# A change to a kernel

A Trainium2 kernel in raw Bass. Each change is traced through the code before it is run; then its result is given, and at the end why.

## The inputs

The reference program's inputs, by name, type and shape:

~~~text
x: float32 [32, 64, 512]
ctx_4096: float32 [32, 64, 512]
g_xattn: float32 [2]
g_ffn: float32 [2]
L0_xattn_Wq: float32 [64, 64]
L0_xattn_bq: float32 [64]
L0_xattn_Wk: float32 [64, 64]
L0_xattn_bk: float32 [64]
L0_xattn_Wv: float32 [64, 64]
L0_xattn_bv: float32 [64]
L0_xattn_Wo: float32 [64, 64]
L0_xattn_bo: float32 [64]
L0_ffn_gate_w: float32 [16, 512]
L0_ffn_w_gate_up: float32 [16, 256, 512]
L0_ffn_w_down: float32 [16, 512, 128]
L0_ffn_shared_w_gate_up: float32 [1024, 512]
L0_ffn_shared_w_down: float32 [512, 512]
L1_xattn_Wq: float32 [64, 64]
L1_xattn_bq: float32 [64]
L1_xattn_Wk: float32 [64, 64]
L1_xattn_bk: float32 [64]
L1_xattn_Wv: float32 [64, 64]
L1_xattn_bv: float32 [64]
L1_xattn_Wo: float32 [64, 64]
L1_xattn_bo: float32 [64]
L1_ffn_qweight: int32 [8, 512, 16]
L1_ffn_lut4: float32 [512, 16]
L1_ffn_lut8: float32 [512, 256]
L1_ffn_bias: float32 [512]
~~~

## The kernel

This version passes the check below. Parts that the changes do not touch are left out, as marked.

~~~python
from contextlib import ExitStack
import concourse.bass as bass
from concourse import mybir
P = 128
B, C, T = 32, 64, 512
TILES = B * C // P
TC = T // P
HEADS0, WINDOW = 8, 16
HD = C // HEADS0
GROUPS = 2 * HEADS0
LEFT = WINDOW // 2
PADDED = T + WINDOW - 1
HEADS1 = 8
LH = T // HEADS1
EXPERTS, EI, SI = 16, 128, 512
SLOT_TILES = 48
# ... lines 17 to 23 stand in the diff
WORK = 10750
ALU = mybir.AluOpType
ACT = mybir.ActivationFunctionType
AX = mybir.AxisListType
F32, F16, I32, U32 = mybir.dt.float32, mybir.dt.float16, mybir.dt.int32, mybir.dt.uint32
CT = 64
CHUNKS = T // CT
STEPS, ROUNDS = 8, 4
QK_STEPS = ((0, 0, 2, 0), (0, 2, 2, 2), (1, 0, 2, 4), (1, 2, 2, 6), (2, 0, 4, 8), (0, 0, 4, 12))
QK_OF_GROUP = 2, 4, 5, 6
SBANK, RBANK, PB_BANKS = 4, 6, 6
AV_SLOTS = (1, 0), (1, 1), (2, 0), (2, 1), (0, 0), (0, 1), (1, 0), (1, 1)
GW = 4
SLOT = GW * T
A_LINKS = 3
R_LINKS = 4
LATE_EXPERTS = 5
def later(i, first=1):
    return not (isinstance(i, int) and i < first)
def follows(i, n):
    return not (isinstance(i, int) and i + n >= TILES)
def build(nc, a):
    ctx = ExitStack()
    with ctx:
        def sb(name, shape, dt=F32):
            return ctx.enter_context(nc.sbuf_tensor(name, shape, dt))
        def sem(name):
            return ctx.enter_context(nc.semaphore(name))
        X = sb("X", [P, TILES, T])
# ... lines 53 to 60 left out
        veps = sb("veps", [P, 1])
        held = sb("held", [P, 1])
        rstd = sb("rstd", [P, 1])
# ... lines 64 to 69 stand in the diff
        slot_of = sb("slot_of", [P, TILES, 2], U32)
        cols = sb("cols", [P, 4], U32)
        w_exp = sb("w_exp", [P, EXPERTS, TC * 2 * EI + T])
        w_gu = w_exp[:, :, 0:TC * 2 * EI].rearrange("p e (k n) -> p e k n", k=TC)
        w_dn = w_exp[:, :, TC * 2 * EI:]
        work = sb("work", [P, WORK])
        ps = ctx.enter_context(nc.psum_tensor("ps", [P, 8, 512], F32))
        used = {}
        def carve(area, key, n):
            at = used.get(key, 0)
            used[key] = at + n
            assert used[key] <= area.shape[1], (key, used[key])
            return area[:, at:at + n]
# ... lines 83 to 85 left out
        w1 = lambda n: carve(work, 1, n)
        late = w_exp[:, EXPERTS - LATE_EXPERTS:, :].rearrange("p e n -> p (e n)")
        w1l = lambda n: carve(late, "1l", n)
        q = w1(T)
        k_pad = w1(PADDED + 1)
        v_pad = w1(PADDED + 1)
        diff = w1(WINDOW * CT)
# ... lines 93 to 102 stand in the diff
        ssum = w1(CT)
        srec = w1(CT)
        lg = w1(EXPERTS)
# ... lines 106 to 118 stand in the diff
        posi = w2(TILES * 2).bitcast(I32)
# ... lines 120 to 137 stand in the diff
        at_most = prod[0:1].rearrange("p i k e -> p (i k e)")
        e1 = w2(TILES)
        den = w2(TILES)
        lut = w2(4 * CODES).rearrange("p (o c) -> p o c", o=4)
# ... lines 142 to 149 stand in the diff
        act2 = [w2(EI) for _ in range(UNROLL)]
        act2T = [w2(EI) for _ in range(UNROLL)]
        ysb = [w2(T) for _ in range(UNROLL)]
# ... lines 153 to 159 stand in the diff
        assert used[2] <= WORK - 4 * T, used
        wlT = w3(4 * T).rearrange("p (k o) -> p k o", k=4)
        yg = [w3(T) for _ in range(2)]
        qT = w3(T)
        kT = w3(T)
        vv = [w3(T) for _ in range(2)]
# ... lines 166 to 178 left out
        y_rows = y_slots.rearrange("(r s) d -> r s d", s=SLOT_TILES)
        x_rows = a["x"].rearrange("b c t -> (b c) t")
        c_rows = a["ctx"].rearrange("b c t -> (b c) t")
        o_rows = a["out"].rearrange("b c t -> (b c) t")
        S = {}
        for name in """zeroed small_loaded layer1_loaded shared_loaded iota_done ident_done gates_done gbias_done x_loaded ctx_loaded
                experts_loaded stats_ready veps_ready rstd_ready a_normed b_normed normed
                late_loaded
                heads_done heads_turned spread_ready q_projected k_projected v_projected q_copied k_copied v_copied
# ... lines 188 to 194 stand in the diff
                qk3_ready v_done v3_copied prT_ready halves_ready half_mixed top_ready s3_done d_link d3_ready e3_done p3_ready pT_done av_done
                xh_ready wo3_done xo3_ready xf_turned xfT_ready y3_done out_ready out_stored""".split():
            S[name] = sem(name)
        for u in range(UNROLL):
# ... lines 199 to 203 left out
        def windows(t, start, n, step, width):
            return bass.AP(t.tensor, t.offset + start, [list(t.ap[0]), [step, n], [1, width]])
        def chunk_windows(t, start):
            return bass.AP(t.tensor, t.offset + start, [list(t.ap[0]), [CT, 4], [1, GW], [1, CT]])
        def spread_bank(m, c):
            return (SBANK + 4 * m + c) % PB_BANKS
# ... lines 210 to 215 stand in the diff
        @block.sync
        def _(sp):
            def load(dst, src, sm=s.small_loaded):
                sp.dma_start(dst, src).then_inc(sm, 16)
            load(X[:, 0, :], x_rows[0:P, :], s.x_loaded)
            load(ctx_t[:, :], c_rows[0:P, :], s.ctx_loaded)
            sp.wait_ge(s.zeroed, 1)
            for h in range(2):
                rows = slice(h * C, (h + 1) * C)
                load(w_att[rows, 0:4, rows], a["w_att0"])
            def load_x(i):
                sp.wait_ge(s.x_loaded, 16 * i)
                sp.dma_start(X[:, bass.ds(i, 1), :], x_rows[bass.ds(i * P, P), :]).then_inc(s.x_loaded, 16)
            def load_ctx(i):
                sp.wait_ge(s.v_projected, i)
                sp.dma_start(ctx_t[:, :], c_rows[bass.ds(i * P, P), :]).then_inc(s.ctx_loaded, 16)
            def load_expert(e, done=s.experts_loaded):
                sp.dma_start(w_exp[:, bass.ds(e, 1), 0:TC * 2 * EI], a["w_gu"][bass.ds(e * P, P), :]).then_inc(done, 16)
                sp.dma_start(w_exp[:, bass.ds(e, 1), TC * 2 * EI:], a["w_dn"][bass.ds(e * P, P), :]).then_inc(done, 16)
            def store_x2(i):
                sp.wait_ge(s.b_normed, i + 1)
                sp.dma_start(x2_rows[bass.ds(i * P, P), :], x2).then_inc(s.x2_stored, 16)
# ... lines 238 to 250 left out
            for h in range(2):
                rows = slice(h * C, (h + 1) * C)
                load(w_att[rows, 4:8, rows], a["w_att1"], s.layer1_loaded)
            turn(0, before=False)
            with sp.Fori(1, EXPERTS - LATE_EXPERTS) as i:
                turn(i)
            with sp.Fori(EXPERTS - LATE_EXPERTS, TILES - 2) as i:
                turn(i, expert=False)
            last = TILES - 1
# ... lines 260 to 272 stand in the diff
                    sp.dma_start(y_rows[:, bass.ds(UNROLL * it + u, 1), :], ysb[u]).then_inc(S_(f"y_stored{u}"), 16)
            for u in range(UNROLL):
                sp.wait_ge(S_(f"dn_done{u}"), TURNS)
            for h in range(2):
                for n, name in enumerate(["bq1", "bk1"]):
                    load(bqk[:, n, h * C:(h + 1) * C], a[name].partition_broadcast(P), s.const3_loaded)
            load(bias_ffn, a["bias"].partition_broadcast(P), s.const3_loaded)
            def out_tile(i):
                sp.wait_ge(s.out_ready, i + 1)
                sp.dma_start(o_rows[bass.ds(i * P, P), :], obuf).then_inc(s.out_stored, 16)
            def next_ctx(i):
                sp.wait_ge(s.v_done, i)
                sp.dma_start(ctx_t[:, :], c_rows[bass.ds(i * P, P), :]).then_inc(s.ctx_loaded, 16)
# ... lines 286 to 293 left out
            out_tile(last)
            sp.wait_ge(s.out_stored, 16 * TILES)
            sp.wait_ge(s.x2_stored, 16 * TILES)
        @block.gpsimd
        def _(pool):
# ... lines 299 to 302 left out
            pool.iota(iota16, pattern=[[1, EXPERTS]], base=0, channel_multiplier=0,
                      allow_small_or_imprecise_dtypes=True).then_inc(s.iota_done, 1)
            pool.memset(ident[:, :], 0.0).then_inc(s.ident_done, 1)
# ... lines 306 to 311 stand in the diff
                mine = heads[:, f, :, 16 * f:16 * (f + 1)]
                pool.memset(mine, 1.0).then_inc(s.heads_done, 1)
                pool.wait_ge(s.heads_done, 3 * f + 2)
                pool.affine_select(out=mine, in_=mine, compare_op=ALU.is_ge, fill=0.0, base=0,
                                   pattern=[[0, 4], [-HD, 16]], channel_multiplier=1).then_inc(s.heads_done, 1)
                pool.wait_ge(s.heads_done, 3 * f + 3)
                pool.affine_select(out=mine, in_=mine, compare_op=ALU.is_ge, fill=0.0, base=HD - 1,
                                   pattern=[[0, 4], [HD, 16]], channel_multiplier=-1).then_inc(s.heads_done, 1)
            def root():
                pool.wait_ge(s.stats_ready, 1)
                pool.sem_clear(s.stats_ready)
                pool.tensor_scalar(veps[:, :], mv[:, 1:2], EPS, None, ALU.add).then_inc(s.veps_ready, 1)
                pool.wait_ge(s.veps_ready, 1)
                pool.sem_clear(s.veps_ready)
                pool.tensor_tensor(rstd[:, :], veps[:, :], consts[:, 0:1], ALU.pow).then_inc(s.rstd_ready, 1)
            def add_ffn(i):
# ... lines 328 to 333 stand in the diff
                if after:
                    root()
# ... lines 336 to 341 stand in the diff
            with pool.Fori(2, TILES - 1) as i:
                turn(i)
            turn(TILES - 1, after=False)
            pool.wait_ge(s.w_done, STEPS * TILES)
            pool.memset(ones, 1.0).then_inc(s.tri_ready, 1)
            pool.memset(tri, 1.0).then_inc(s.tri_ready, 1)
            pool.iota(token, pattern=[[P, TILES]], base=0, channel_multiplier=1,
                      allow_small_or_imprecise_dtypes=True).then_inc(s.tri_ready, 1)
            pool.iota(slot_no, pattern=[[1, SLOT_TILES]], base=0, channel_multiplier=0,
                      allow_small_or_imprecise_dtypes=True).then_inc(s.tri_ready, 1)
            pool.iota(row_no, pattern=[[1, P]], base=0, channel_multiplier=0,
                      allow_small_or_imprecise_dtypes=True).then_inc(s.tri_ready, 1)
            pool.iota(codes, pattern=[[1, CODES]], base=0, channel_multiplier=0,
                      allow_small_or_imprecise_dtypes=True).then_inc(s.tri_ready, 1)
            pool.memset(low_bits.bitcast(mybir.dt.uint8), 1).then_inc(s.tri_ready, 1)
# ... lines 357 to 373 stand in the diff
                        pool.wait_ge(S_(f"gathered{u}"), 16 * it)
                        pool.wait_ge(S_(f"turned{u}"), it)
                    pool.tensor_copy(cols[:, u:u + 1], ids[:, bass.ds(UNROLL * it + u, 1)]).then_inc(S_(f"col_ready{u}"), 1)
                    pool.wait_ge(S_(f"col_ready{u}"), 1)
                    pool.sem_clear(S_(f"col_ready{u}"))
                    pool.indirect_dma_start(out=xg[u], out_offset=None, in_=x2_rows,
# ... lines 380 to 385 stand in the diff
                pool.wait_ge(S_(f"y_stored{u}"), 16 * (TURNS))
                pool.wait_ge(S_(f"dn_done{u}"), TURNS)
            def gather(i):
                for k in range(2):
                    gathered = (s.y1_gathered, s.y2_gathered)[k]
                    if later(i):
                        pool.wait_ge(gathered, 16 * i)
                        pool.wait_ge(s.xn_ready, i)
                    pool.tensor_copy(cols[:, k:k + 1], slot_of[:, bass.ds(i, 1), k]).then_inc(s.y_col, 1)
                    pool.wait_ge(s.y_col, 1)
                    pool.sem_clear(s.y_col)
                    pool.indirect_dma_start(out=yg[k], out_offset=None, in_=y_slots,
                                            in_offset=bass.IndirectOffsetOnAxis(ap=cols[:, k:k + 1], axis=0)
                                            ).then_inc(gathered, 16)
            def add_bias(i):
                pool.wait_ge(s.normed, i + 1)
                pool.tensor_tensor(X[:, bass.ds(i, 1), :], X[:, bass.ds(i, 1), :], bias_ffn.unsqueeze(1),
                                   ALU.add).then_inc(s.bias_added, 1)
# ... lines 404 to 425 left out
        def _(act_e):
# ... lines 427 to 443 left out
            def copy_v(i):
                sc.wait_ge(s.v_projected, i + 1)
# ... lines 446 to 464 left out
            def gate_ffn(i):
                sc.wait_ge(s.down_done, i + 1)
                if later(i):
                    sc.wait_ge(s.ffn_added, i)
                sc.activation(xffn, ps[:, 0, :], ACT.Copy, scale=gates[:, 2:3]).then_inc(s.xffn_ready, 1)
# ... lines 470 to 567 left out
        def _(dve):
# ... lines 569 to 588 left out
            def qk(i, n):
                slot, at, nw, w = QK_STEPS[n]
# ... lines 591 to 661 left out
            def top_experts(i):
                dve.wait_ge(s.top_ready, 1)
                dve.sem_clear(s.top_ready)
                dve.max_index(topi, top, lg).then_inc(s.r_link, 1)
                dve.tensor_tensor(margin[:, bass.ds(i, 1)], top[:, 1:2], top[:, 0:1], ALU.subtract).then_inc(s.r_link, 1)
            def expert_numbers(i):
                dve.wait_ge(s.r_link, R_LINKS * i + 2)
                dve.tensor_copy(topf, topi[:, 0:2]).then_inc(s.r_link, 1)
            def mark_experts(i):
                dve.wait_ge(s.r_link, R_LINKS * i + 3)
                for k in range(2):
                    dve.tensor_scalar(onehot[:, bass.ds(i, 1), k, :].squeeze(1), iota16, topf[:, k:k + 1], None,
                                      ALU.is_equal).then_inc(s.r_link if k else s.routed, 1)
            def gate_in(i):
                dve.wait_ge(s.tanh_done, i + 1)
                dve.scalar_tensor_tensor(th, th, 1.0, ps[:, 0, :], ALU.add, ALU.mult).then_inc(s.gated, 1)
            def up_in(i):
                dve.wait_ge(s.gated, i + 1)
                dve.wait_ge(s.u_done, i + 1)
                if later(i):
                    dve.wait_ge(s.down_done, i)
                dve.scalar_tensor_tensor(actT, th, 0.5, ps[:, 1, :], ALU.mult, ALU.mult).then_inc(s.act_ready, 1)
# ... lines 684 to 723 left out
            for n in range(2):
                dve.tensor_tensor(gbias[:, n:n + 1], bias_att[:, 4 * n + 3:4 * n + 4], gates[:, n:n + 1],
                                  ALU.mult).then_inc(s.gbias_done, 1)
            turn(0, before=False)
# ... lines 728 to 735 left out
            def link(ins):
                links[0] += 1
                ins.then_inc(s.c_link, 1)
# ... lines 739 to 762 stand in the diff
            src = ntile
            for n, d in enumerate((1, 2, 4, 8)):
                dst = cum[n % 2]
                dve.tensor_copy(dst[:, 0:d], src[:, 0:d])
# ... lines 767 to 789 stand in the diff
                am = at_most[:, 0:half * EXPERTS].rearrange("p (s e) -> p s e", e=EXPERTS)
                link(dve.tensor_tensor(am, first[0:1, :].unsqueeze(1).broadcast_to([1, half, EXPERTS]),
# ... lines 792 to 813 stand in the diff
                                               low_bits.broadcast_to([P, 4 * 4 * 16]),
                                               ALU.logical_shift_right, ALU.bitwise_and)
            link(ins)
            for b in range(1, 4):
                link(dve.scalar_tensor_tensor(bits[:, 0], bits[:, b], b, bits[:, 0],
                                              ALU.logical_shift_left, ALU.bitwise_or))
            link(dve.tensor_copy(code.rearrange("p o (w j n) -> p (o w) n j", j=4, n=8),
                                 bits[:, 0].rearrange("p m n -> p (m n)").bitcast(mybir.dt.uint8)
                                 .rearrange("p (m n j) -> p m n j", n=8, j=4)))
            def expert_turn(it):
                for u in range(UNROLL):
                    dve.wait_ge(S_(f"th2_done{u}"), it + 1)
                    dve.scalar_tensor_tensor(th2[u], th2[u], 1.0, ps[:, 2 + u, 0:EI], ALU.add, ALU.mult).then_inc(S_(f"act2_ready{u}"), 1)
                    dve.wait_ge(S_(f"act2_ready{u}"), 2 * it + 1)
                    dve.scalar_tensor_tensor(act2[u], th2[u], 0.5, ps[:, 2 + u, EI:2 * EI], ALU.mult, ALU.mult).then_inc(S_(f"act2_ready{u}"), 1)
                dve.wait_ge(s.added, it + 1)
                dve.scalar_tensor_tensor(picked, code, codes[:, bass.ds(it, 1)],
                                         lut[:, :, bass.ds(it, 1)].broadcast_to([P, 4, T]),
                                         ALU.is_equal, ALU.mult).then_inc(s.picked_ready, 1)
                dve.wait_ge(s.picked_ready, it + 1)
                dve.tensor_tensor(wl, wl, picked, ALU.add).then_inc(s.added, 1)
# ... lines 835 to 840 stand in the diff
                for k in range(2):
                    if k:
# ... lines 843 to 845 left out
                    dve.scalar_tensor_tensor(X[:, bass.ds(i, 1), :], yg[k].unsqueeze(1), comb[:, k, bass.ds(i, 1)],
                                             X[:, bass.ds(i, 1), :], ALU.mult, ALU.add).then_inc(s.half_mixed, 1)
# ... lines 848 to 851 left out
                normalise(row_tile(i), xn[:, :], s.xn_ready)
            def copy_qk(i, m):
                dve.wait_ge((s.q3_done, s.k3_done)[m], i + 1)
                dve.tensor_tensor((qT, kT)[m].rearrange("p (j o) -> p j o", j=TC),
                                  ps[:, 2 + m, :].rearrange("p (j o) -> p j o", j=TC),
                                  bqk[:, m, :].unsqueeze(1).broadcast_to([P, TC, P]), ALU.add).then_inc(s.qk3_ready, 1)
# ... lines 858 to 861 left out
            def finish(i):
# ... lines 863 to 866 left out
                dve.scalar_tensor_tensor(obuf.unsqueeze(1), ps[:, 7:8, :], gates[:, 3:4], X[:, bass.ds(i, 1), :],
                                         ALU.mult, ALU.add).then_inc(s.out_ready, 1)
            def residual3(i):
                dve.wait_ge(s.xo3_ready, i + 1)
                dve.tensor_tensor(X[:, bass.ds(i, 1), :], X[:, bass.ds(i, 1), :], xo[:, :].unsqueeze(1),
                                  ALU.add).then_inc(s.x1_ready, 1)
# ... lines 873 to 880 left out
            def turn3(i):
                dve.wait_ge(s.s3_done, i + 1)
                dve.tensor_reduce(m3, s3v, AX.X, ALU.max).then_inc(s.d_link, 1)
# ... lines 884 to 888 left out
                dve.tensor_reduce(s3, d3v, AX.X, ALU.add).then_inc(s.d_link, 1)
# ... lines 890 to 892 left out
                dve.tensor_tensor(d3v, d3v, per_head(r3), ALU.mult).then_inc(s.p3_ready, 1)
# ... lines 894 to 917 left out
        def _(pe):
            def mm(out, lhsT, rhs, start=True, stop=True, **kw):
                return pe.matmul(out, lhsT, rhs, start=start, stop=stop, **kw)
            def turn4(out, src, done):
                for j in range(4):
                    ins = pe.transpose(out[:, j * P:(j + 1) * P], src[:, j * P:(j + 1) * P], ident[:, :])
# ... lines 924 to 936 left out
            def scores(i, g):
# ... lines 938 to 941 left out
                for f in range(2):
                    for c in range(4):
                        at = (2 * c + f) * CT
                        ins = mm(ps[32 * c:32 * (c + 1), SBANK + g // 2, g % 2 * GW * CT:(g % 2 + 1) * GW * CT],
                                 heads[:, f, 0, :], slot[:, :, at:at + CT], f == 0, f == 1)
                ins.then_inc(s.d_done, 1)
            def spread_round(m):
                for f in range(2):
                    for c in range(4):
                        rows = slice(32 * c, 32 * (c + 1))
                        ins = mm(ps[:, spread_bank(m, c), f * GW * CT:(f + 1) * GW * CT], spread[rows, f, :],
                                 diff[rows, m * GW * CT:(m + 1) * GW * CT])
                ins.then_inc(s.bc_done, 1)
            def out_step(n):
                par = n % 2
                for w in range(GW):
                    for r in range(2):
                        rows = slice(r * C, (r + 1) * C)
                        to = r if w % 2 == 0 else 1 - r
                        ins = mm(ps[to * C:(to + 1) * C, RBANK + w % 2, par * 4 * CT:(par + 1) * 4 * CT],
                                 w_att[rows, 3, rows], half_slot(n)[rows, w * 4 * CT:(w + 1) * 4 * CT],
                                 n == 0 and w < 2, n == STEPS - 1 and w >= 2)
                ins.then_inc(s.w_done, 1)
# ... lines 965 to 981 left out
            def route(i):
                pe.wait_ge(s.x2T_ready, i + 1)
                for k in range(TC):
                    ins = mm(ps[:, 3, 0:EXPERTS], x2T[:, k * P:(k + 1) * P], w_router[:, k, :], k == 0, k == TC - 1)
                ins.then_inc(s.logits_done, 1)
            def gate_up(i, half, f):
                if f == 0 and half == 0 and later(i):
                    pe.wait_ge(s.xffn_ready, i)
                for k in range(TC):
                    at = half * SI + f * P
                    ins = mm(ps[:, half, f * P:(f + 1) * P], w_sgu[:, k, at:at + P], x2T[:, k * P:(k + 1) * P],
                             k == 0, k == TC - 1)
                if f == 3:
                    ins.then_inc(s.u_done if half else s.g_done, 1)
            def down(i, f):
                if f == 0:
                    pe.wait_ge(s.act_ready, i + 1)
                ins = mm(ps[:, 0, :], actT[:, f * P:(f + 1) * P], w_sdn[:, f, :], f == 0, f == 3)
                if f == 3:
                    ins.then_inc(s.down_done, 1)
# ... lines 1002 to 1036 left out
            turn(0, before2=False, before=False)
            pe.wait_ge(s.shared_loaded, 16 * 3)
            turn(1, before2=False)
            with pe.Fori(2, TILES - 1) as i:
                turn(i)
# ... lines 1042 to 1071 stand in the diff
                return pe.value_load(exp_id[0:1, bass.ds(UNROLL * it + u, 1)], min_val=0, max_val=EXPERTS - 1)
            def turn_xg(it, u):
                pe.wait_ge(S_(f"gathered{u}"), 16 * (it + 1))
                turn4(ps[:, u % 2, :], xg[u], S_(f"turned{u}"))
            def turn_act2(it):
# ... lines 1077 to 1090 stand in the diff
                    turn_act2(it - 1)
# ... lines 1092 to 1100 stand in the diff
                                 w_gu[:, bass.ds(e, 1), k, :], k == 0, k == TC - 1)
                    ins.then_inc(S_(f"gu_done{u}"), 1)
            expert_turn(0)
            expert_turn(1)
# ... lines 1105 to 1111 stand in the diff
                    ins = mm(ps[:, 2, j * P:(j + 1) * P], xn[:, j * P:(j + 1) * P], w_att[:, 4, :])
                ins.then_inc(s.q3_done, 1)
            def k3(i):
                pe.wait_ge(s.ctx_loaded, 16 * (TILES + 1 + i))
                for j in range(TC):
                    ins = mm(ps[:, 3, j * P:(j + 1) * P], ctx_t[:, j * P:(j + 1) * P], w_att[:, 5, :])
                ins.then_inc(s.k3_done, 1)
            def v3(i):
                if later(i):
                    pe.wait_ge(s.v3_copied, 3 * i)
                mm(ps[:, 4, :], w_att[:, 6, :], ctx_t[:, :]).then_inc(s.v_done, 1)
            def scores(i):
                pe.wait_ge(s.qk3_ready, 2)
                pe.sem_clear(s.qk3_ready)
                for f in range(2):
                    rows = slice(f * LH, (f + 1) * LH)
                    for b in range(2):
                        for j in range(TC):
                            at = slice(j * P + b * C, j * P + (b + 1) * C)
                            ins = mm(ps[b * C:(b + 1) * C, f, j * C:(j + 1) * C], qT[rows, at], kT[rows, at])
                ins.then_inc(s.s3_done, 1)
# ... lines 1133 to 1135 left out
            def weighted(i):
# ... lines 1137 to 1140 left out
                for f in range(2):
                    rows = slice(f * C, (f + 1) * C)
                    for b in range(2):
                        v = vv[0 if b == f else 1]
                        for j in range(TC):
                            ins = mm(ps[b * C:(b + 1) * C, f, j * LH:(j + 1) * LH],
                                     prT[rows, j * P + b * C:j * P + (b + 1) * C],
                                     v[rows, (2 * j + f) * LH:(2 * j + f + 1) * LH])
                ins.then_inc(s.av_done, 1)
            def wo3(i):
                pe.wait_ge(s.xh_ready, i + 1)
                mm(ps[:, 6, :], w_att[:, 7, :], xh).then_inc(s.wo3_done, 1)
# ... lines 1153 to 1155 left out
            def linear(i, k):
# ... lines 1157 to 1160 left out
                ins = mm(ps[:, 7, :], xfT[:, k * P:(k + 1) * P], wlT[:, k, :], k == 0, k == 3)
                if k == 3:
                    ins.then_inc(s.y3_done, 1)
# ... lines 1164 to 1181 left out
            pe.wait_ge(s.ysb_ready0, TURNS)
            v3(0)
            pe.wait_ge(s.ysb_ready1, TURNS)
            pe.wait_ge(s.ysb_ready2, TURNS)
            pe.wait_ge(s.added, 1 + CODES)
            for k in range(4):
                for o in range(4):
                    ins = pe.transpose(ps[:, WL_BANKS[k], o * P:(o + 1) * P], wl[:, o, k * P:(k + 1) * P], ident[:, :])
                ins.then_inc(s.wl_turned, 1)
# ... lines 1191 to 1235 left out
~~~

## The check

Each version is built for the chip and then run in the instruction-level simulator with its race detector on. The run must end, and the outputs must be finite and agree with the reference within bounds. A version can fail by a data race, a semaphore race, a deadlock, NaN or inf, wrong values, a read of memory that it has not written, or a refusal by the build. The simulator fills memory that was never written with NaN and refuses most reads of bytes that still belong to an earlier tile.

## Change 1, to the kernel above

~~~diff
--- before.py
+++ after.py
@@ -17,7 +17,6 @@
 SLOTS = SLOT_TILES * P
 UNROLL = 3
 TURNS = SLOT_TILES // UNROLL
-POOL_CHOICES = tuple(range(1, 2 * TILES, 2))
 WL_BANKS = 0, 1, 6, 7
 CODES = 16
 EPS = 1e-5
@@ -64,6 +63,7 @@
         ctx_t = sb("ctx_t", [P, T])
         xn = sb("xn", [P, T])
         xo = sb("xo", [P, T])
+        counts = xo[:, 0:(TILES + 1) * EXPERTS].rearrange("p (i e) -> p i e", e=EXPERTS)
         onehot = sb("onehot", [P, TILES, 2, EXPERTS])
         margin = sb("margin", [P, TILES])
         comb = sb("comb", [P, 2, TILES])
@@ -93,10 +93,12 @@
         heads = w1(2 * P).rearrange("p (f g j) -> p f g j", f=2, g=4)
         spread = w1(2 * P).rearrange("p (f c) -> p f c", f=2)
         attended = used[1]
+        xo2 = w1(T)
         x2 = w1(T)
         x2T = w1(T)
         th = w1(T)
         actT = w1(T)
+        xffn = w1(T)
         w_router = w1(TC * EXPERTS).rearrange("p (k e) -> p k e", k=TC)
         iota16 = w1(EXPERTS)
         smax = w1(CT)
@@ -106,13 +108,11 @@
         top = w1(8)
         topi = w1(8).bitcast(U32)
         topf = w1(2)
-        xo2 = w1(T)
-        xffn = w1(T)
         zr = [w1l(SLOT) for _ in range(3)]
         w2 = lambda n: carve(work, 2, n)
         tri = w2(P)
         ones = w2(P)
-        chosen = w2(TILES * EXPERTS).rearrange("p (i e) -> p i e", e=EXPERTS)
+        rank = w2(TILES * EXPERTS).rearrange("p (i e) -> p i e", e=EXPERTS)
         prod = w2(TILES * 2 * EXPERTS).rearrange("p (i k e) -> p i k e", k=2, e=EXPERTS)
         pos = w2(TILES * 2)
         base = w2(TILES * 2)
@@ -120,18 +120,14 @@
         rowi = w2(TILES * 2).bitcast(I32)
         tili = w2(TILES * 2).bitcast(I32)
         rowf = w2(TILES * 2)
-        tilf = w2(TILES * 2)
         cnt = w2(EXPERTS)
         cnti = w2(EXPERTS).bitcast(I32)
         cum = [w2(EXPERTS) for _ in range(2)]
-        scan = [w2((TILES + 1) * EXPERTS) for _ in range(2)]
         ntile = w2(EXPERTS)
         first = w2(EXPERTS)
         token = w2(TILES)
         ids = w2(SLOT_TILES).bitcast(U32)
         row_no = w2(P)
-        row_no16 = w2(P // 2).bitcast(F16)
-        slot_no16 = w2(SLOT_TILES // 2).bitcast(F16)
         slot_no = w2(SLOT_TILES)
         exp_of = w2(SLOT_TILES)
         exp_id = w2(SLOT_TILES).bitcast(I32)
@@ -142,8 +138,8 @@
         words = w2(4 * 4 * 16).bitcast(I32).rearrange("p (b o w) -> p b o w", b=4, o=4)
         codes = w2(CODES)
         low_bits = w2(1).bitcast(I32)
-        assert used[2] <= attended
-        to_row = work[:, used[2]:used[2] + TILES * P].bitcast(F16).rearrange("p (c r) -> p c r", r=P)
+        assert used[2] <= attended and used[1] + TILES * P <= WORK - 4 * T
+        to_row = work[:, used[1]:used[1] + TILES * P].bitcast(F16).rearrange("p (c r) -> p c r", r=P)
         xg = [w2(T) for _ in range(UNROLL)]
         xT = [w2(T) for _ in range(UNROLL)]
         th2 = [w2(EI) for _ in range(UNROLL)]
@@ -153,7 +149,7 @@
         w2s = lambda n: carve(w_shared, "2s", n)
         code = w2s(4 * T).rearrange("p (o i) -> p o i", o=4)
         picked = w2s(4 * T).rearrange("p (o i) -> p o i", o=4)
-        to_tile = w2s(TILES * SLOT_TILES).bitcast(F16).rearrange("p (c s) -> p c s", s=SLOT_TILES)
+        to_tile = [t[:, 0:TILES * SLOT_TILES // 2].bitcast(F16).rearrange("p (c s) -> p c s", s=SLOT_TILES) for t in (xn, ctx_t)]
         bits = picked.rearrange("p o i -> p (o i)").bitcast(I32).rearrange("p (b m n) -> p b m n", b=4, n=8)
         w3 = lambda n: carve(w_exp.rearrange("p e n -> p (e n)"), 3, n)
         wl = work[:, WORK - 4 * T:WORK].rearrange("p (o i) -> p o i", o=4)
@@ -188,7 +184,7 @@
                 qk_done d_done diff_read exp_done p_ready bc_done av_read w_done r_read xo2_ready x1_done
                 x1_ready a_link x2_stored x2_turned x2T_ready logits_done logits_read r_link routed gated g_done u_done
                 tanh_done act_ready act_turned actT_ready down_done xffn_ready ffn_added
-                c_link tri_ready numbers_ready ranked slots_ready e1_done to_row_ready d_to_tile_ready p_to_tile_ready
+                c_link tri_ready counted ranked slots_ready e1_done to_row_ready d_to_tile_ready p_to_tile_ready
                 ids_summed ids_ready tables_loaded
                 experts_known picked_ready added
                 y_col wl_turned wlT_ready const3_loaded gated_bias bias_added y1_gathered y2_gathered q3_done k3_done xn_ready
@@ -210,6 +206,8 @@
         def half_slot(n):
             slot, h = AV_SLOTS[n]
             return zr[slot][:, h * (SLOT // 2):(h + 1) * (SLOT // 2)]
+        def token_of(h):
+            return token[:, h * 8:(h + 1) * 8].unsqueeze(2).unsqueeze(3).broadcast_to([P, TILES // 2, 2, SLOT_TILES])
         N_FIRST = 2 + 2 + 1
         N_LAYER1 = 2
         block = ctx.enter_context(nc.Block())
@@ -260,13 +258,13 @@
             turn(TILES - 2, expert=False)
             turn(last, expert=False)
             store_x2(last)
-            sp.wait_ge(s.v_projected, TILES)
-            sp.dma_start(ctx_t[:, :], c_rows[0:P, :]).then_inc(s.ctx_loaded, 16)
             sp.wait_ge(s.w_done, STEPS * TILES)
             load(lut, a["lut4"], s.tables_loaded)
             load(words, a["words"], s.tables_loaded)
             for e in range(EXPERTS - LATE_EXPERTS, EXPERTS):
                 load_expert(e, s.late_loaded)
+            sp.wait_ge(s.ids_ready, 1)
+            sp.dma_start(ctx_t[:, :], c_rows[0:P, :]).then_inc(s.ctx_loaded, 16)
             with sp.Fori(0, TURNS) as it:
                 for u in range(UNROLL):
                     sp.wait_ge(S_(f"ysb_ready{u}"), it + 1)
@@ -306,6 +304,7 @@
             pool.wait_ge(s.ident_done, 1)
             pool.affine_select(out=ident[:, :], in_=ident[:, :], compare_op=ALU.not_equal, fill=1.0, base=0,
                                pattern=[[-1, P]], channel_multiplier=1).then_inc(s.ident_done, 1)
+            pool.memset(counts[:, 0, :], 0.0).then_inc(s.counted, 1)
             pool.memset(heads, 0.0).then_inc(s.heads_done, 1)
             pool.wait_ge(s.heads_done, 1)
             for f in range(2):
@@ -328,6 +327,15 @@
                 pool.wait_ge(s.xffn_ready, i + 1)
                 pool.tensor_tensor(X[:, bass.ds(i, 1), :], X[:, bass.ds(i, 1), :], xffn.unsqueeze(1),
                                    ALU.add).then_inc(s.ffn_added, 1)
+            def count(i):
+                pool.wait_ge(s.routed, i + 1)
+                pool.wait_ge(s.counted, 2 * i + 1)
+                pool.tensor_tensor(counts[:, bass.ds(i + 1, 1), :], counts[:, bass.ds(i, 1), :],
+                                   onehot[:, bass.ds(i, 1), 0, :], ALU.add).then_inc(s.counted, 1)
+                pool.wait_ge(s.r_link, R_LINKS * (i + 1))
+                pool.wait_ge(s.counted, 2 * i + 2)
+                pool.tensor_tensor(counts[:, bass.ds(i + 1, 1), :], counts[:, bass.ds(i + 1, 1), :],
+                                   onehot[:, bass.ds(i, 1), 1, :], ALU.add).then_inc(s.counted, 1)
             def turn(i, before2=True, before=True, after=True):
                 if before:
                     root()
@@ -336,6 +344,8 @@
                 if before2:
                     pool.wait_ge(s.bc_done, ROUNDS * i + 1)
                     add_ffn(i - 2)
+                if before:
+                    count(i - 1)
             root()
             turn(0, before2=False, before=False)
             turn(1, before2=False)
@@ -357,17 +367,19 @@
             pool.wait_ge(s.tri_ready, 7)
             pool.affine_select(out=tri, in_=tri, compare_op=ALU.is_ge, fill=0.0, base=-1,
                                pattern=[[1, P]], channel_multiplier=-1).then_inc(s.tri_ready, 1)
+            pool.memset(wl, 0.0).then_inc(s.added, 1)
             root()
             add_ffn(TILES - 2)
             pool.wait_ge(s.slots_ready, 1)
-            add_ffn(TILES - 1)
-            pool.wait_ge(s.ffn_added, TILES)
+            pool.tensor_tensor(to_tile[1], slot_no.unsqueeze(1).broadcast_to([P, TILES, SLOT_TILES]),
+                               base[:, TILES:2 * TILES].unsqueeze(2).broadcast_to([P, TILES, SLOT_TILES]),
+                               ALU.is_equal).then_inc(s.p_to_tile_ready, 1)
+            pool.wait_ge(s.p_to_tile_ready, 1)
+            pool.tensor_tensor(to_tile[1].rearrange("p (i k) s -> p i k s", k=2), to_tile[1].rearrange("p (i k) s -> p i k s", k=2),
+                               token_of(1), ALU.mult).then_inc(s.p_to_tile_ready, 1)
+            pool.wait_ge(s.ids_ready, 1)
             pool.wait_ge(s.x2_stored, 16 * TILES)
-            for c in POOL_CHOICES:
-                pool.tensor_scalar(to_tile[:, c, :], slot_no, base[:, c:c + 1], token[:, c // 2:c // 2 + 1],
-                                   ALU.is_equal, ALU.mult).then_inc(s.p_to_tile_ready, 1)
-            pool.memset(wl, 0.0).then_inc(s.added, 1)
-            pool.wait_ge(s.ids_ready, 1)
+            pool.wait_ge(s.u_done, TILES)
             def gather_slots(it):
                 for u in range(UNROLL):
                     if later(it):
@@ -380,6 +392,7 @@
                                             in_offset=bass.IndirectOffsetOnAxis(ap=cols[:, u:u + 1], axis=0)
                                             ).then_inc(S_(f"gathered{u}"), 16)
             gather_slots(0)
+            add_ffn(TILES - 1)
             with pool.Fori(1, TURNS) as it:
                 gather_slots(it)
             for u in range(UNROLL):
@@ -739,24 +752,14 @@
                 dve.wait_ge(s.c_link, links[0])
             dve.wait_ge(s.r_link, R_LINKS * TILES)
             dve.wait_ge(s.routed, TILES)
+            dve.wait_ge(s.counted, 2 * TILES - 1)
+            last = TILES - 1
+            link(dve.tensor_tensor(counts[:, TILES, :], counts[:, last, :], onehot[:, last, 0, :], ALU.add))
+            link(dve.tensor_tensor(counts[:, TILES, :], counts[:, TILES, :], onehot[:, last, 1, :], ALU.add))
             dve.wait_ge(s.tri_ready, 8)
-            dve.tensor_copy(row_no16, row_no).then_inc(s.numbers_ready, 1)
-            dve.tensor_copy(slot_no16, slot_no).then_inc(s.numbers_ready, 1)
-            link(dve.tensor_tensor(chosen, onehot[:, :, 0, :], onehot[:, :, 1, :], ALU.add))
             dve.wait_ge(s.ranked, 1)
             n_rank = TILES * EXPERTS
-            dve.memset(scan[0][:, 0:EXPERTS], 0.0)
-            link(dve.tensor_copy(scan[0][:, EXPERTS:], ps[:, 5, 0:n_rank]))
-            src = scan[0]
-            for n, d in enumerate((1, 2, 4, 8)):
-                dst = scan[(n + 1) % 2]
-                w = d * EXPERTS
-                dve.tensor_copy(dst[:, 0:w], src[:, 0:w])
-                link(dve.tensor_tensor(dst[:, w:], src[:, w:], src[:, 0:n_rank + EXPERTS - w], ALU.add))
-                src = dst
-            link(dve.tensor_tensor(src[:, 0:n_rank], src[:, 0:n_rank], ps[:, 4, 0:n_rank], ALU.add))
-            rank = src.rearrange("p (i e) -> p i e", e=EXPERTS)
-            link(dve.tensor_scalar(cnt, rank[:, TILES, :], float(P - 1), None, ALU.add))
+            link(dve.tensor_scalar(cnt, ps[:, 4, n_rank:n_rank + EXPERTS], float(P - 1), None, ALU.add))
             link(dve.tensor_copy(cnti, cnt))
             link(dve.tensor_scalar(cnti, cnti, 7, None, ALU.logical_shift_right))
             link(dve.tensor_copy(ntile, cnti))
@@ -767,23 +770,35 @@
                 link(dve.tensor_tensor(dst[:, d:], src[:, d:], src[:, 0:EXPERTS - d], ALU.add))
                 src = dst
             link(dve.tensor_tensor(first, src, ntile, ALU.subtract))
-            gate_in(TILES - 1)
-            up_in(TILES - 1)
+            link(dve.scalar_tensor_tensor(rank, first.unsqueeze(1).broadcast_to([P, TILES, EXPERTS]), float(P),
+                                          ps[:, 4, 0:n_rank].rearrange("p (i e) -> p i e", e=EXPERTS), ALU.mult, ALU.add))
             link(dve.tensor_tensor(prod, onehot[:, :, :, :],
-                                   rank[:, 0:TILES, :].unsqueeze(2).broadcast_to([P, TILES, 2, EXPERTS]), ALU.mult))
+                                   rank.unsqueeze(2).broadcast_to([P, TILES, 2, EXPERTS]), ALU.mult))
             link(dve.tensor_reduce(pos, prod, AX.X, ALU.add))
-            link(dve.tensor_tensor(prod, onehot[:, :, :, :].rearrange("p i k e -> p (i k) e"),
-                                   first.unsqueeze(1).broadcast_to([P, 2 * TILES, EXPERTS]), ALU.mult))
-            link(dve.tensor_reduce(base, prod, AX.X, ALU.add))
             link(dve.tensor_copy(posi, pos))
             dve.tensor_scalar(rowi, posi, P - 1, None, ALU.bitwise_and)
             link(dve.tensor_scalar(tili, posi, 7, None, ALU.logical_shift_right))
             dve.tensor_copy(rowf, rowi)
-            link(dve.tensor_copy(tilf, tili))
-            link(dve.tensor_tensor(base, base, tilf, ALU.add))
+            link(dve.tensor_copy(base, tili))
             dve.scalar_tensor_tensor(slot_of[:, :, :].rearrange("p i k -> p (i k)"), rowf, float(SLOT_TILES), base,
                                      ALU.mult, ALU.add).then_inc(s.slots_ready, 1)
-            am = at_most[:, 0:SLOT_TILES // 2 * EXPERTS].rearrange("p (s e) -> p s e", e=EXPERTS)
+            def rows_of(g):
+                c = slice(8 * g, 8 * (g + 1))
+                dve.tensor_tensor(to_row[:, c, :], row_no.unsqueeze(1).broadcast_to([P, 8, P]),
+                                  rowf[:, c].unsqueeze(2).broadcast_to([P, 8, P]), ALU.is_equal).then_inc(s.to_row_ready, 1)
+            rows_of(0)
+            dve.tensor_tensor(to_tile[0], slot_no.unsqueeze(1).broadcast_to([P, TILES, SLOT_TILES]),
+                              base[:, 0:TILES].unsqueeze(2).broadcast_to([P, TILES, SLOT_TILES]),
+                              ALU.is_equal).then_inc(s.d_to_tile_ready, 1)
+            dve.wait_ge(s.d_to_tile_ready, 1)
+            dve.tensor_tensor(to_tile[0].rearrange("p (i k) s -> p i k s", k=2), to_tile[0].rearrange("p (i k) s -> p i k s", k=2),
+                              token_of(0), ALU.mult).then_inc(s.d_to_tile_ready, 1)
+            for g in range(1, 4):
+                rows_of(g)
+            gate_in(last)
+            up_in(last)
+            dve.wait_ge(s.ids_summed, 1)
+            dve.tensor_copy(ids, ps[:, 6, 0:SLOT_TILES]).then_inc(s.ids_ready, 1)
             half = 24
             for n in range(2):
                 hs = slice(n * half, (n + 1) * half)
@@ -792,22 +807,13 @@
                                        slot_no[0:1, hs].unsqueeze(2).broadcast_to([1, half, EXPERTS]), ALU.is_le))
                 link(dve.tensor_reduce(exp_of[0:1, hs], am, AX.X, ALU.add))
             dve.tensor_scalar(exp_id[0:1, :], exp_of[0:1, :], -1.0, None, ALU.add).then_inc(s.experts_known, 1)
-            dve.wait_ge(s.ffn_added, TILES)
-            dve.wait_ge(s.x2_stored, 16 * TILES)
-            dve.wait_ge(s.numbers_ready, 2)
-            for c in range(2 * TILES):
-                dve.tensor_scalar(to_row[:, c, :], row_no16, rowf[:, c:c + 1], None, ALU.is_equal).then_inc(s.to_row_ready, 1)
-                if c not in POOL_CHOICES:
-                    dve.tensor_scalar(to_tile[:, c, :], slot_no16, base[:, c:c + 1], token[:, c // 2:c // 2 + 1],
-                                      ALU.is_equal, ALU.mult).then_inc(s.d_to_tile_ready, 1)
             dve.wait_ge(s.e1_done, 1)
             link(dve.tensor_scalar(den, e1, 1.0, None, ALU.add))
             link(dve.reciprocal(den, den))
             dve.tensor_scalar(comb[:, 0, :], den, gates[:, 2:3], None, ALU.mult)
             link(dve.scalar_tensor_tensor(comb[:, 1, :], e1, gates[:, 2:3], den, ALU.mult, ALU.mult))
-            dve.wait_ge(s.ids_summed, 1)
-            dve.tensor_copy(ids, ps[:, 6, 0:SLOT_TILES]).then_inc(s.ids_ready, 1)
             dve.wait_ge(s.tables_loaded, 32)
+            dve.wait_ge(s.down_done, TILES)
             flat_words = words.rearrange("p b o w -> p (b o w)")
             for sh in range(8):
                 ins = dve.scalar_tensor_tensor(bits[:, :, :, sh].rearrange("p b m -> p (b m)"), flat_words, sh,
@@ -835,6 +841,7 @@
             expert_turn(0)
             with dve.Fori(1, TURNS) as it:
                 expert_turn(it)
+            dve.wait_ge(s.ffn_added, TILES)
             dve.wait_ge(s.const3_loaded, 16 * 5)
             dve.tensor_scalar(bias_ffn, bias_ffn, gates[:, 3:4], None, ALU.mult).then_inc(s.gated_bias, 1)
             def mix(i):
@@ -1042,30 +1049,37 @@
             turn(TILES - 1, after=False)
             for f in range(4):
                 down(TILES - 2, f)
+            pe.wait_ge(s.tri_ready, 8)
+            pe.wait_ge(s.counted, 2 * TILES - 1)
+            def ranks(i, n, start):
+                out = ps[:, 4, i * EXPERTS:(i + n) * EXPERTS].rearrange("p (i e) -> p i e", e=EXPERTS)
+                for k in range(2):
+                    mm(out, tri, onehot[:, i:i + n, k, :], start and k == 0, False)
+                mm(out, ones, counts[:, i:i + n, :], False, False)
+            ranks(0, TILES - 1, True)
             turn_x2(TILES - 1)
             route(TILES - 1)
-            for f in range(4):
+            for f in range(2):
                 gate_up(TILES - 1, 0, f)
-            pe.wait_ge(s.tri_ready, 8)
-            pe.wait_ge(s.c_link, 1)
-            flat = chosen.rearrange("p i e -> p (i e)")
-            mm(ps[:, 4, 0:TILES * EXPERTS], tri, flat)
-            mm(ps[:, 5, 0:TILES * EXPERTS], ones, flat).then_inc(s.ranked, 1)
+            pe.wait_ge(s.c_link, 2)
+            ranks(TILES - 1, 1, False)
+            mm(ps[:, 4, TILES * EXPERTS:(TILES + 1) * EXPERTS], ones, counts[:, TILES, :], False, True).then_inc(s.ranked, 1)
+            for f in range(2, 4):
+                gate_up(TILES - 1, 0, f)
             for f in range(4):
                 gate_up(TILES - 1, 1, f)
+            for c in range(2 * TILES):
+                half, at = divmod(c, TILES)
+                if c % 8 == 0:
+                    pe.wait_ge(s.to_row_ready, c // 8 + 1)
+                if at == 0:
+                    pe.wait_ge((s.d_to_tile_ready, s.p_to_tile_ready)[half], 2)
+                ins = mm(ps[:, 6, 0:SLOT_TILES], to_row[:, c, :], to_tile[half][:, at, :], c == 0, c == 2 * TILES - 1)
+            ins.then_inc(s.ids_summed, 1)
             for f in range(4):
                 down(TILES - 1, f)
-            for c in range(2 * TILES):
-                pe.wait_ge(s.to_row_ready, c + 1)
-                by_pool = sum(n <= c for n in POOL_CHOICES)
-                if c in POOL_CHOICES:
-                    pe.wait_ge(s.p_to_tile_ready, by_pool)
-                else:
-                    pe.wait_ge(s.d_to_tile_ready, c + 1 - by_pool)
-                ins = mm(ps[:, 6, 0:SLOT_TILES], to_row[:, c, :], to_tile[:, c, :], c == 0, c == 2 * TILES - 1)
-            ins.then_inc(s.ids_summed, 1)
+            pe.wait_ge(s.ids_ready, 1)
             pe.wait_ge(s.experts_known, 1)
-            pe.wait_ge(s.ids_ready, 1)
             pe.wait_ge(s.experts_loaded, 16 * 2 * (EXPERTS - LATE_EXPERTS))
             pe.wait_ge(s.late_loaded, 16 * 2 * LATE_EXPERTS)
             def expert_of(it, u):
@@ -1077,14 +1091,17 @@
                 for u in range(UNROLL):
                     pe.wait_ge(S_(f"act2_ready{u}"), 2 * it + 2)
                     pe.transpose(ps[:, 2 + u, 0:EI], act2[u], ident[:, :]).then_inc(S_(f"act2_turned{u}"), 1)
-            def expert_down(it):
+            def expert_down(it, experts):
                 for u in range(UNROLL):
-                    e = expert_of(it, u)
+                    e = experts[u]
                     pe.wait_ge(S_(f"act2T_ready{u}"), it + 1)
                     if later(it):
                         pe.wait_ge(S_(f"ysb_ready{u}"), it)
                     mm(ps[:, 5 + u, :], act2T[u], w_dn[:, bass.ds(e, 1), :]).then_inc(S_(f"dn_done{u}"), 1)
             def expert_turn(it):
+                if later(it):
+                    before = [expert_of(it - 1, u) for u in range(UNROLL)]
+                experts = [expert_of(it, u) for u in range(UNROLL)]
                 turn_xg(it, 0)
                 turn_xg(it, 1)
                 if later(it):
@@ -1092,9 +1109,9 @@
                 pe.wait_ge(s.xT_ready0, it + 1)
                 turn_xg(it, 2)
                 if later(it):
-                    expert_down(it - 1)
+                    expert_down(it - 1, before)
                 for u in range(UNROLL):
-                    e = expert_of(it, u)
+                    e = experts[u]
                     pe.wait_ge(S_(f"xT_ready{u}"), it + 1)
                     for k in range(TC):
                         ins = mm(ps[:, 2 + u, 0:2 * EI], xT[u][:, k * P:(k + 1) * P],
@@ -1105,7 +1122,7 @@
             with pe.Fori(2, TURNS) as it:
                 expert_turn(it)
             turn_act2(TURNS - 1)
-            expert_down(TURNS - 1)
+            expert_down(TURNS - 1, [expert_of(TURNS - 1, u) for u in range(UNROLL)])
             def q3(i):
                 pe.wait_ge(s.xn_ready, i + 1)
                 for j in range(TC):
~~~

### Trace

1. Hunks in order.
 - Constants: `POOL_CHOICES` removed.
 - SBUF: `counts` becomes a view of `xo` columns 0:272. `xo2` and `xffn` move earlier in `work`.
 - `rank` replaces `chosen`. `tilf`, `scan` and the fp16 number rows go.
 - `to_row` moves to `used[1]`. `to_tile` becomes two views, in `xn` and `ctx_t`.
 - Semaphore `counted` replaces `numbers_ready`; `token_of` is added.
 - SP: the `ctx_t` reload moves after `ids_ready`.
 - Pool: memset of `counts`, new `count(i)`, earlier `wl` memset, new `to_tile[1]`. `add_ffn(TILES - 1)` moves behind `gather_slots(0)`, and a wait on `u_done` is added.
 - DVE: ranks come from PSUM bank 4. `rows_of`, `to_tile[0]` and `ids` move. `ffn_added` is awaited only after the expert loop.
 - PE: `ranks` accumulate in bank 4, the token sum in bank 6 goes before `down(15)`, and expert numbers are read early.

2. Space in `work`, in fp32 columns. Layer 1: 512 + 528 + 528 + 1024 + 256 + 256 = 3104 = `attended`, from the printed carves. `xo2` 3104, `x2` 3616, `x2T` 4128, `th` 4640, `actT` 5152, `xffn` 5664 to 6176. Then 64 + 16 + 3·64 + 16 + 8 + 8 + 2 gives `used[1]` = 6482. `to_row` takes 6482 to 8530, and 8530 <= 10750 - 2048 = 8702, so the new assert holds. The second carve reaches 2017 at `low_bits`, under 3104. Then `xg` 2017–3553, `xT` 3553–5089, `th2` to 5473, `act2` to 5857, `act2T` to 6241, `ysb` to 7777. `to_row` overlaps `ysb`, but `ysb` follows `expert_down` on PE, which follows the token sum. Space closes. The overlap of `xffn` with `act2` and `act2T` is kept for step 8.

3. Does `counted` add up? The memset makes 1. `count(0)` waits for 1 and 2 and leaves 3; `count(7)` waits for 15 and 16; `count(14)` waits for 29 and 30 and leaves 31. Turns 1 to 15 call it, and the consumers wait for `2 * TILES - 1` = 31. `onehot` is covered by `routed` >= i+1 (k = 0) and `r_link` >= 4(i+1) (k = 1); the four `r_link` increments per tile are the two in `top_experts`, `topf` and the k = 1 mark. Index 15 is written by `count(14)`, index 16 by DVE under the first two links, and PE waits `c_link` >= 2. This closes as far as printed; the layer-1 uses of `xo`, if any, are left out.

4. Are the ranks right? `tri` times both one-hots gives the earlier tokens in the tile, and `ones` times `counts[i]` gives earlier tiles. One start, at i = 0 and k = 0, clears the `has_written` bits of bank 4. The Trainium skill's PSUM page says a matmul without that flag overwrites where the bit is clear and adds where it is set, so columns 240:256 and 256:272 begin fresh. `turn_x2`'s bank is left out; `route` writes bank 3 and `gate_up` banks 0 and 1. Earlier bank-4 readers precede `w_done`, and `tri_ready` 8 follows 128 `w_done`.

5. Positions: `first`·128 + rank, so `& 127` gives the row and `>> 7` the tile including `first`. That replaces the old separate sum exactly. All values stay below 6144 + 128, which fp32 holds.

6. `to_tile`: each view has 16·48/2 = 384 columns of the 512. c = 0..15 uses tokens 0:8 twice each, c = 16..31 tokens 8:16. Each half signals 2, and PE waits for 2. `to_row_ready` steps 1 to 4 at c = 0, 8, 16, 24. The `ctx_t` reload waits for `ids_ready`, which follows `ids_summed`, so PE has finished reading. `xn` and `ctx_t` had their last layer-1 projections before the `w_done` of tile 15. No fault here.

7. What did the removed waits protect? Formerly DVE waited `ffn_added` TILES before the choices, so `ids_ready` and everything after it followed `add_ffn(15)`, hence `xffn_ready` 16, hence ACT's read in `gate_ffn(15)`: `sc.activation(xffn, ps[:, 0, :], ...)`. Now PE runs the token sum, then `down(15)` into `ps[:, 0, :]`, then waits `ids_ready`, `experts_known`, `experts_loaded`, `late_loaded`, then `turn_xg(0, 0)`:
`pe.wait_ge(S_(f"gathered{u}"), 16 * (it + 1))` and `turn4(ps[:, u % 2, :], xg[u], ...)`.
With u = 0 that writes bank 0 again. Question: which wait makes it follow ACT's read of bank 0?
 - `ids_ready`: DVE needs `ids_summed`, issued before `down(15)`. It does not depend on `gate_ffn(15)`.
 - `experts_known`: DVE work on `first` and `slot_no`, placed before `dve.wait_ge(s.down_done, TILES)`. No dependence.
 - `gathered0` >= 16: Pool issues the DMA after `slots_ready`, `p_to_tile_ready`, `ids_ready`, `x2_stored` and `u_done` 16, and after `add_ffn(14)`, which needs only `xffn_ready` 15. No dependence on 16.
 - The weight loads come from SP, the late ones behind `w_done`.
 The only `xffn_ready` wait on PE is in `gate_up` for tile i, with value i, so tile 15 asks for 15. Nothing asks for 16. PE queue order puts the transposes after `down(15)`, but ACT's reader is another engine that only starts at `down_done` 16. So ACT may be reading bank 0 while PE overwrites it: a data race, and on the same bank and quadrants the collision that the PSUM page describes. Hidden ACT waits cannot repair it, because PE's chain above never waits on ACT after `down(15)`.

8. A second place: `add_ffn(15)` on Pool reads `xffn` (5664–6176) after `gather_slots(0)`. DVE's `expert_turn(0)` writes `act2[1]` at 5601–5729 and `act2[2]` at 5729–5857, both over `xffn`. DVE waits `th2_done`, `act2_ready` and, for the table, `down_done`; its `ffn_added` wait now stands after the loop. ACT's own order covers its write of `xffn`, but Pool's read is ordered by nothing printed. Whether ACT waits on `ffn_added` before `th2` is left out. Likely a second race of the same kind.

9. Deadlock? Pool's `gather_slots(0)` needs `u_done` 16, which PE signals in `gate_up` after `c_link` 2 and before the token sum. The token sum needs `p_to_tile_ready` 2, which Pool gives before that wait. `up_in(15)` on DVE precedes the `ids` copy and needs only `u_done`, `gated` and `down_done` 15. No cycle in the printed lines.

10. Weighing: counts, ranks, layout and the token sum hold. The fault that does not hang on hidden lines is bank 0, where `turn_xg(0, 0)` is not ordered after `gate_ffn(15)`; the reuse of `xffn` by `act2` follows. In practice the gather's latency may hide the overlap in time, but the check looks for missing order. Forecast: the race detector reports a data race at the start of the expert loop.

Verdict before the run: it fails with a data race (chance of passing: 8 in 100).

### Result

The version was refused by the build.

~~~text
AssertionError: tensor_tensor on nc.gpsimd: is_equal with in0 dt.float32, in1 dt.float32 and out dt.float16 has no Pool-engine datapath: with a floating-point out the Pool engine runs only pow, or add, subtract and mult on floating-point inputs (neuron-cc: NCC_IBIR766 "the Pool engine only supports pow/add/subtract/mult for float TensorTensor", or NCC_IXCG966 / NCC_IXCG083 when in0 is a 32- or 64-bit integer); use nc.vector.tensor_tensor
  line 1250, in kernel: build(nc, aps)
  line 295, in build: @block.gpsimd
  line 374, in _: pool.tensor_tensor(to_tile[1], slot_no.unsqueeze(1).broadcast_to([P, TILES, SLOT_TILES]),
~~~

## Trying a fix

The message refuses line 374, Pool's `tensor_tensor` into `to_tile[1]`: `is_equal` on two float32 inputs with a float16 output, where Pool's float `tensor_tensor` has only pow, add, subtract and mult. The change replaced Pool's per-column `tensor_scalar`, which passed with `is_equal` and `mult` into float16. A repair must build the same half with that accepted form: 16 instructions, c = 16 to 31, tokens 8 to 15, each raising `p_to_tile_ready`, so PE must await `TILES`. The other printed Pool `tensor_tensor` lines use add or pow. The refusal hides the faults of steps 7 and 8. PE needs `xffn_ready` 16 before reusing bank 0, and DVE needs `ffn_added` 16 before `act2[1]` and `act2[2]` overwrite `xffn`; both waits are supplied.

~~~diff
--- before.py
+++ after.py
@@ -372,10 +372,7 @@
             add_ffn(TILES - 2)
             pool.wait_ge(s.slots_ready, 1)
-            pool.tensor_tensor(to_tile[1], slot_no.unsqueeze(1).broadcast_to([P, TILES, SLOT_TILES]),
-                               base[:, TILES:2 * TILES].unsqueeze(2).broadcast_to([P, TILES, SLOT_TILES]),
-                               ALU.is_equal).then_inc(s.p_to_tile_ready, 1)
-            pool.wait_ge(s.p_to_tile_ready, 1)
-            pool.tensor_tensor(to_tile[1].rearrange("p (i k) s -> p i k s", k=2), to_tile[1].rearrange("p (i k) s -> p i k s", k=2),
-                               token_of(1), ALU.mult).then_inc(s.p_to_tile_ready, 1)
+            for c in range(TILES, 2 * TILES):
+                pool.tensor_scalar(to_tile[1][:, c - TILES, :], slot_no, base[:, c:c + 1], token[:, c // 2:c // 2 + 1],
+                                   ALU.is_equal, ALU.mult).then_inc(s.p_to_tile_ready, 1)
             pool.wait_ge(s.ids_ready, 1)
             pool.wait_ge(s.x2_stored, 16 * TILES)
@@ -839,8 +836,8 @@
                 dve.wait_ge(s.picked_ready, it + 1)
                 dve.tensor_tensor(wl, wl, picked, ALU.add).then_inc(s.added, 1)
+            dve.wait_ge(s.ffn_added, TILES)
             expert_turn(0)
             with dve.Fori(1, TURNS) as it:
                 expert_turn(it)
-            dve.wait_ge(s.ffn_added, TILES)
             dve.wait_ge(s.const3_loaded, 16 * 5)
             dve.tensor_scalar(bias_ffn, bias_ffn, gates[:, 3:4], None, ALU.mult).then_inc(s.gated_bias, 1)
@@ -1074,5 +1071,5 @@
                     pe.wait_ge(s.to_row_ready, c // 8 + 1)
                 if at == 0:
-                    pe.wait_ge((s.d_to_tile_ready, s.p_to_tile_ready)[half], 2)
+                    pe.wait_ge((s.d_to_tile_ready, s.p_to_tile_ready)[half], (2, TILES)[half])
                 ins = mm(ps[:, 6, 0:SLOT_TILES], to_row[:, c, :], to_tile[half][:, at, :], c == 0, c == 2 * TILES - 1)
             ins.then_inc(s.ids_summed, 1)
@@ -1081,4 +1078,5 @@
             pe.wait_ge(s.ids_ready, 1)
             pe.wait_ge(s.experts_known, 1)
+            pe.wait_ge(s.xffn_ready, TILES)
             pe.wait_ge(s.experts_loaded, 16 * 2 * (EXPERTS - LATE_EXPERTS))
             pe.wait_ge(s.late_loaded, 16 * 2 * LATE_EXPERTS)
~~~

The Pool lines use the instruction form that the passing kernel built, and PE's count matches its 16 increments. The added waits cannot close a cycle: `xffn_ready` 16 needs `down_done` 16 and likely `ffn_added` 15, both earlier, and `ffn_added` 16 follows `gather_slots(0)`, which needs nothing from DVE's expert loop. The remaining risk is hidden by the refusal: the bank used by `turn_x2(TILES - 1)`, the accumulation flags in bank 4, or a layer-1 use of `xo`. Passing is more likely than not. Chance of passing: 72 in 100.

The patched version passed the check.

The pass confirms the `tensor_scalar` form and its count of 16; no run tested either added wait alone, nor was the patched version run on a chip. It cures the fault for the check, giving up Pool's wide form and DVE's late `ffn_added` wait. "The refusal hides the faults" is not shown; step 8's rests on left-out ACT lines. "use add or pow" misses `token_of(1), ALU.mult`, which the patch removed. "A repair must build the same half with that accepted form" is too strong: the message itself names `nc.vector.tensor_tensor` as another way.

## Why change 1 failed

The deciding rule comes from the build: what Pool accepts depends on the instruction as well as on the operation and the dtypes. Before the change the compare ran on Pool as a `tensor_scalar`, with `slot_no` as the tensor input and `base` and `token` as per-column pointer scalars, and that form passed. The two ordering waits have no part in the refusal.

On a chip. The build refuses this version, so no program exists and nothing reaches a chip.

The trace in hindsight. Step 6 went wrong. It checked the size of the `to_tile` views, the token split and the semaphore counts, then wrote "No fault here" without setting engine, instruction, operation and dtypes side by side. The printed code showed the change of instruction and the float32 inputs with a float16 output; the exact list of allowed operations comes from the message.

Steps 7 and 8 named orderings that the refused build never tested. The order that step 7 misses is absent from the printed PE lines; step 8 rests in part on left-out ACT lines, as it says. Its overlap recounts correctly, and `act2T` at 5857–6241 reaches into `xffn` too. The patched version closes both with a PE wait for `xffn_ready` 16 and DVE's `ffn_added` wait before `expert_turn(0)`. Whether the detector would have reported either is not shown. Step 10 repeated the miss of step 6 when it said that the token sum holds, and it forecast a race where the build refuses before any run.

To carry over. When a change puts an operation into a Pool `tensor_tensor`, as here in place of a per-column `tensor_scalar`, check the operation together with the input and output dtypes against what Pool accepts for that instruction; a compare such as `is_equal` into a float output is refused there.
